# A change to a kernel

A Trainium2 kernel in raw Bass. Each change is traced through the code before it is run; then its result is given, and at the end why.

## The inputs

The reference program's inputs, by name, type and shape:

~~~text
x: float32 [32, 256, 512]
ctx_512: float32 [32, 256, 256]
L0_xattn_Wq: float32 [512, 512]
L0_xattn_bq: float32 [512]
L0_xattn_Wk: float32 [256, 512]
L0_xattn_bk: float32 [512]
L0_xattn_Wv: float32 [256, 512]
L0_xattn_bv: float32 [512]
L0_xattn_gamma: float32 [512]
L0_xattn_beta: float32 [512]
L1_xattn_Wq: float32 [512, 512]
L1_xattn_bq: float32 [512]
L1_xattn_Wk: float32 [256, 512]
L1_xattn_bk: float32 [512]
L1_xattn_Wv: float32 [256, 512]
L1_xattn_bv: float32 [512]
L1_xattn_Wo: float32 [512, 512]
L1_xattn_bo: float32 [512]
~~~

## The kernel

This version passes the check below. Parts that the changes do not touch are left out, as marked.

~~~python
from contextlib import ExitStack
import concourse.bass as bass
from concourse import mybir
F32 = mybir.dt.float32
F32R = mybir.dt.float32r
ALU = mybir.AluOpType
ACT = mybir.ActivationFunctionType
AX_X = mybir.AxisListType.X
P = 128
BANKS = 8
LOWEST = -3.4028235e38
EPS = 1e-6
FRONT = {"xT", "cT", "rb", "y", "s0", "rs", "wc", "pr"}
# ... lines 14 to 24 stand in the diff
    for t in STEADY:
        if t[0] in ("rb", "rs"):
            bank[t] = (turn + 3) % BANKS
        else:
            bank[t] = turn % BANKS
            turn += 1
    for n, t in enumerate(PREP0 + PREP1A + PREP1B + PREP1C):
        bank[t] = n % BANKS
    return bank
BANK = place_banks()
def front_only(order):
    return [t for t in order if t[0] in FRONT]
def insert_after(order, tile, extra):
    at = order.index(tile) + 1
    return order[:at] + extra + order[at:]
FIRST = insert_after(insert_after(insert_after(front_only(STEADY), ("y", 1), PREP1A), ("s0", 1), PREP1B),
                     ("wc", 1), PREP1C)
FIRST = PREP0 + FIRST
LAST = [t for t in STEADY if t[0] not in FRONT]
class Iteration:
    def __init__(self, pairs, known, j=None):
        self.pairs, self.known, self.j = pairs, known, j
        self.front = j is not None or known < pairs
        self.back = j is not None or known > 0
        self.parity = known % 2
    def times(self, per, plus):
        return self.known * per + plus if self.j is None else self.j * (2 * per) + (self.known * per + plus)
# ... lines 52 to 63 left out
def two_cross_attentions(nc, x, ctx, wq0, bq0, wk0, bk0, wv0, bv0, gamma, beta,
                         wq1, bq1, wk1, bk1, wv1, bv1, wo1, bo1, out):
    S, T, D = x.shape
    M, C = ctx.shape[1:]
    PAIRS = S // 2
    KD, KC = D // P, C // P
    J = 2 * T // P
    RT, RM = T // P, M // P
    SCALE = float(D) ** -0.5
# ... lines 73 to 76 left out
    with ExitStack() as whole:
        def sb(name, shape, dt=F32, scope=whole):
            return scope.enter_context(nc.sbuf_tensor(name, shape, dt))
        def pair(name, shape, scope=whole):
            return sb(name + "_hi", shape, F32R, scope), sb(name + "_lo", shape, F32R, scope)
        def sem(name):
            return whole.enter_context(nc.semaphore(name))
        psum = [whole.enter_context(nc.psum_tensor(f"bank{b}", [P, 512], F32)) for b in range(BANKS)]
        ident = sb("ident", [P, P])
        ones_r = sb("ones_r", [P, P], F32R)
# ... lines 87 to 100 stand in the diff
        Y = pair("y", [P, KC, J * P])
        E0 = sb("e0", [P, 2, RM, T])
        N = sb("n", [P, J, D])
        RS = sb("rs", [P, J * P], F32R)
        prod = [sb("prod0", [P, D]), sb("prod1", [P, D])]
        r0 = sb("r0", [P, J])
        r0s = sb("r0s", [P, J])
        RB = sb("rb", [P, J * P])
# ... lines 109 to 117 left out
        with ExitStack() as stage0:
            wq0_sb = sb("wq0_sb", [P, KD, D], scope=stage0)
            wk0_sb = sb("wk0_sb", [P, KC, D], scope=stage0)
            wv0_sb = sb("wv0_sb", [P, KC, D], scope=stage0)
            wqT0 = sb("wqT0", [P, KD, D], scope=stage0)
            wkT0 = sb("wkT0", [P, KD, C], scope=stage0)
            bv0_b = sb("bv0_b", [P, D], scope=stage0)
            bv0_hi = sb("bv0_hi", [P, D], F32R, scope=stage0)
        CT_odd, CN_odd = pair("cT_odd", [P, KC, J * P]), pair("cn_odd", [P, J, C])
        W = pair("w", [P, 2, RM, T])
        WC = pair("wc", [P, 2, KC, T])
# ... lines 129 to 135 stand in the diff
            wv1_sb = sb("wv1_sb", [P, KC, D], scope=stage1)
# ... lines 137 to 142 stand in the diff
        PC = pair("pc", [P, 2, KC, T])
        E1 = sb("e1", [P, 2, RT, M])
        R = sb("r", [P, J, D])
        filled = [sem(f"filled{b}") for b in range(BANKS)]
        emptied = [sem(f"emptied{b}") for b in range(BANKS)]
        x_loaded = [sem("x_even_loaded"), sem("x_odd_loaded")]
        ctx_loaded = sem("ctx_loaded")
# ... lines 150 to 159 stand in the diff
        r0_ready, r0s_ready, exp0_ready = sem("r0_ready"), sem("r0s_ready"), sem("exp0_ready")
        mx0_ready, neg0_ready, rinv0_ready = sem("mx0_ready"), sem("neg0_ready"), sem("rinv0_ready")
        bv0_rounded, bv0_zeroed, bv0_ready = sem("bv0_rounded"), sem("bv0_zeroed"), sem("bv0_ready")
        rs_hi_ready = sem("rs_hi_ready")
        stats_ready, mv_ready = sem("stats_ready"), sem("mv_ready")
        var_ready, rstd_ready, n_ready = sem("var_ready"), sem("rstd_ready"), sem("n_ready")
        prod_ready, r1_ready = sem("prod_ready"), sem("r1_ready")
        mx1_ready, top1_ready, neg1_ready, rinv1_ready = (sem("mx1_ready"), sem("top1_ready"),
                                                          sem("neg1_ready"), sem("rinv1_ready"))
        scaled_ready, resid_ready = sem("scaled_ready"), sem("resid_ready")
        block = whole.enter_context(nc.Block())
        def at(tile):
            return psum[BANK[tile]]
        def wait_filled(eng, it, name, k=0):
            eng.wait_ge(filled[BANK[name, k]], it.fill((name, k)))
        def wait_emptied(eng, it, name, k=0):
            eng.wait_ge(emptied[BANK[name, k]], it.fill((name, k)))
# ... lines 177 to 184 left out
        def _(sp):
            def known_early(it, value):
                if it.j is not None:
                    sp.compute_val(value)
                return value
            def rows_of(t, start):
                return t[bass.ds(start, J * P), :].rearrange("(j p) d -> p j d", p=P)
            def by_partition(v):
# ... lines 193 to 207 stand in the diff
            def iteration(it):
                more = it.j is not None or it.known < PAIRS - 1
                if more:
                    upcoming = known_early(it, it.times(J * P, J * P))
                    cT_filled = known_early(it, it.fill(("cT", KC - 1)))
# ... lines 213 to 217 left out
                if more:
                    if it.back:
                        sp.wait_ge(n_ready, n_made)
                    sp.dma_start(XN[1 - it.parity][:], rows_of(x_rows, upcoming))\
                        .then_inc(x_loaded[1 - it.parity], 16)
                    sp.wait_ge(filled[BANK["cT", KC - 1]], cT_filled)
                    sp.wait_ge(cn_lo, cn_cut)
                    sp.dma_start(ctxn[:], rows_of(ctx_rows, upcoming)).then_inc(ctx_loaded, 16)
                if it.back:
                    for j in range(J):
                        sp.wait_ge(emptied[BANK["out", j]], out_made[j])
                    sp.dma_start(rows_of(out_rows, finished), R[:]).then_inc(rows_in_or_stored, 16)
            run(sp, iteration)
            sp.wait_ge(rows_in_or_stored, 16 * (ROWS + PAIRS))
        @block.tensor
        def _(pe):
            def begin(it, name, k=0):
                n = it.fill((name, k))
                if it.j is not None or n > 1:
                    pe.wait_ge(emptied[BANK[name, k]], n - 1)
                return at((name, k))
            def end(mm, name, k=0):
                mm.then_inc(filled[BANK[name, k]], 1)
            def passes(w, m):
                return ((w[0], m[0]), (w[0], m[1]), (w[1], m[0]))
            def product(dst, terms, last=True, first=True):
                for n, (w, m) in enumerate(terms):
                    mm = pe.matmul(dst, w, m, start=first and n == 0, stop=last and n == len(terms) - 1)
                return mm
            def transposes(it, name, k, blocks):
                dst = begin(it, name, k)
                for n, src in enumerate(blocks):
# ... lines 250 to 257 stand in the diff
                    wait_emptied(pe, it, f"wkT{L}", h)
                for g in range(KD // 2):
                    dst = begin(it, f"wqk{L}", g)
                    for h in range(2):
                        k = 2 * g + h
# ... lines 263 to 276 stand in the diff
                for e in range(KD):
                    transposes(it, "wqT0", e, [wq0_sb[:, k, e * P:(e + 1) * P] for k in range(KD)])
                pe.wait_ge(loaded["wk0"], 16)
# ... lines 280 to 315 stand in the diff
                pe.wait_ge(x_loaded[it.parity], it.loads())
                for k in range(KD):
                    transposes(it, "xT", k, [xn[:, j, k * P:(k + 1) * P] for j in range(J)])
                pe.wait_ge(ctx_loaded, it.times(16, 16))
                for c in range(KC):
                    transposes(it, "cT", c, [ctxn[:, j, c * P:(c + 1) * P] for j in range(J)])
            def transpose_n(it):
                pe.wait_ge(n_ready, it.times(J, 0))
                for k in range(KD):
                    transposes(it, "nT", k, [N[:, j, k * P:(k + 1) * P] for j in range(J)])
            def project(it, name, source, wqk, src):
                dst = [begin(it, name, c) for c in range(KC)]
                for k in range(KD):
                    wait_emptied(pe, it, source, k)
                    for c in range(KC):
                        w = [h[:, k, c * P:(c + 1) * P] for h in wqk]
                        mm = product(dst[c][:], passes(w, [h[:, k, :] for h in src]),
                                     first=k == 0, last=k == KD - 1)
                        if k == KD - 1:
# ... lines 335 to 341 stand in the diff
                    wait_emptied(pe, it, "y", c)
                for c in range(KC):
                    wait_emptied(pe, it, "cT", c)
                for b in range(2):
                    dst = begin(it, "s0", b)
                    for mt in range(RM):
                        m0 = b * M + mt * P
                        part = dst[:, mt * T:(mt + 1) * T]
                        terms = []
# ... lines 351 to 353 left out
                        mm = product(part, terms)
                    end(mm, "s0", b)
            def scores1(it):
                ct = CT[1 - it.parity]
                for c in range(KC):
                    wait_emptied(pe, it, "y1", c)
                for b in range(2):
                    dst = begin(it, "s1", b)
                    for tt in range(RT):
                        t0 = b * T + tt * P
                        terms = []
# ... lines 365 to 367 left out
                        mm = product(dst[:, tt * M:(tt + 1) * M], terms)
                    end(mm, "s1", b)
            def weigh(it, name, b, cn, probs):
                dst = begin(it, name, b)
                for ct in range(KC):
                    terms = []
# ... lines 374 to 376 left out
                    mm = product(dst[:, ct * T:(ct + 1) * T], terms)
                end(mm, name, b)
            def weigh0(it, b):
                pe.wait_ge(w_lo, it.times(2 * RM, (b + 1) * RM))
                if b == 0:
                    pe.wait_ge(cn_lo, it.times(1, 1))
# ... lines 383 to 386 left out
            def transpose_probs(it, b):
                wait_emptied(pe, it, "s1", b)
                transposes(it, "pt", b, [E1[:, b, tt, mt * P:(mt + 1) * P] for mt in range(RM) for tt in range(RT)])
            def apply(it, name, source, j, left, right):
                b, tt = divmod(j, RT)
                if tt == 0:
                    wait_emptied(pe, it, source, b)
                dst = begin(it, name, j)
                terms = []
                for ct in range(KC):
                    terms += passes([h[:, b, ct, tt * P:(tt + 1) * P] for h in left], [h[:, ct, :] for h in right])
                if name == "pr":
                    if j == 0:
                        wait_emptied(pe, it, "rs")
                    terms.append((RS[:, j * P:(j + 1) * P], bv0_rows[:]))
                end(product(dst[:], terms), name, j)
            def iteration(it):
                begin_it = it.j is None and it.known == 0
# ... lines 405 to 424 left out
                if begin_it:
                    prepare1c(it)
                if it.back:
                    scores1(it)
                if it.front:
# ... lines 430 to 446 stand in the diff
            run(pe, iteration)
        @block.scalar
        def _(act):
            def round_bank(it, name, k, dst, bias=None, scale=None):
                wait_filled(act, it, name, k)
                if bias is not None:
                    i = act.activation(dst, at((name, k))[:], ACT.Identity, bias=bias)
                elif scale is not None:
                    i = act.activation(dst, at((name, k))[:], ACT.Copy, scale=scale)
                else:
                    i = act.activation(dst, at((name, k))[:], ACT.Copy)
                i.then_inc(hi[name] if name in hi else prep_hi, 1)
            def prep_copy(it, name, k, dst, scale=1.0):
                wait_filled(act, it, name, k)
                src = at((name, k))[:, 0:dst.free_size()] if len(dst.shape) == 2 else at((name, k))[:]
# ... lines 462 to 467 stand in the diff
                for g in range(2):
                    prep_copy(it, "wkT0", g, two(wkT0, g))
                act.wait_ge(loaded["wv0"], 16)
                act.activation(WV0[0][:], wv0_sb[:], ACT.Copy).then_inc(wv0_hi, 1)
                act.wait_ge(rows_in_or_stored, 16 * ROWS)
                act.activation(bv0_hi[:], bv0_b[:], ACT.Copy).then_inc(bv0_rounded, 1)
                act.wait_ge(bv0_rounded, 1)
                act.wait_ge(bv0_zeroed, 1)
# ... lines 476 to 491 stand in the diff
                    prep_copy(it, "wkT1", g, two(wkT1, g))
# ... lines 493 to 502 stand in the diff
            def softmax0(it):
                for b in range(2):
                    act.wait_ge(neg0_ready, it.times(2, b + 1))
                    for mt in range(RM):
                        q = b * RM + mt
                        e = act.activation(E0[:, b, mt, :], E0[:, b, mt, :], ACT.Exp,
                                           bias=neg0[:, q:q + 1], accum_out=sum0[:, q:q + 1])
                    e.then_inc(exp0_ready, 1)
                for b in range(2):
                    act.wait_ge(rinv0_ready, it.times(2, b + 1))
                    for mt in range(RM):
                        q = b * RM + mt
                        act.activation(W[0][:, b, mt, :], E0[:, b, mt, :], ACT.Copy,
                                       scale=rinv0[:, q:q + 1]).then_inc(hi["w"], 1)
            def softmax1(it):
                for b in range(2):
                    act.wait_ge(neg1_ready, it.times(2, b - 1))
                    for tt in range(RT):
                        q = b * RT + tt
# ... lines 522 to 529 stand in the diff
            def halves(t, b):
                return t[:, b].rearrange("p k t -> p (k t)")
            def iteration(it):
                begin_it = it.j is None and it.known == 0
                if begin_it:
                    prepare0(it)
                if it.front:
# ... lines 537 to 540 left out
                    act.wait_ge(ctx_loaded, it.times(16, 16))
                    act.activation(CN[it.parity][0][:], ctxn[:], ACT.Copy).then_inc(hi["cn"], 1)
                    for c in range(KC):
                        round_bank(it, "y", c, Y[0][:, c, :], bias=ccol[0][:, c:c + 1])
                if begin_it:
                    prepare1a(it)
                if it.back:
                    for k in range(KD):
# ... lines 549 to 559 stand in the diff
                    for b in range(2):
                        round_bank(it, "wc", b, halves(WC[0], b))
                    wait_filled(act, it, "rs")
                    act.activation(RS[:], at(("rs", 0))[:], ACT.Copy).then_inc(rs_hi_ready, 1)
                if begin_it:
                    prepare1c(it)
                if it.back:
                    softmax1(it)
                    for b in range(2):
                        round_bank(it, "pt", b, halves(PT[0], b))
                    for b in range(2):
                        round_bank(it, "pc", b, halves(PC[0], b))
# ... lines 572 to 578 stand in the diff
                if bias is not None:
                    i = dve.scalar_tensor_tensor(dst, src, bias, high.bitcast(F32), ALU.add, ALU.subtract)
# ... lines 581 to 594 stand in the diff
                dve.tensor_tensor(bv0_rows[row, :], bv0_b[row, :], bv0_hi[row, :].bitcast(F32), ALU.subtract)\
# ... lines 596 to 614 stand in the diff
                   .then_inc(emptied[BANK["bo1", 0]], 1)
                wait_emptied(dve, it, "bo1")
                dve.tensor_tensor(beta_b[:], beta_b[:], bo1_b[:], ALU.add).then_inc(beta_ready, 1)
            def row_terms0(it):
# ... lines 619 to 625 stand in the diff
                    dve.tensor_tensor_reduce(RB[:], XN[it.parity][:, j, :], u_b[0][:], 1.0, 0.0, ALU.mult,
                                             ALU.add, r0[:, j:j + 1]).then_inc(r0_ready, 1)
                dve.wait_ge(r0_ready, it.times(J, J))
                dve.tensor_scalar(r0s[:], r0[:], ccol[0][:, KC:KC + 1], None, ALU.add).then_inc(r0s_ready, 1)
            def maxima0(it):
                for b in range(2):
                    if b == 0:
                        wait_emptied(dve, it, "rb")
                    wait_filled(dve, it, "s0", b)
                    dve.memset(waited[:, b:b + 1], 0.0)
                    for mt in range(RM):
# ... lines 637 to 640 left out
                        i.then_inc(*((emptied[BANK["s0", b]], 1) if mt == RM - 1 else (mx0_ready, 1)))
                    dve.wait_ge(mx0_ready, it.times(2, b + 1))
                    wait_emptied(dve, it, "s0", b)
                    q = slice(b * RM, (b + 1) * RM)
                    dve.tensor_scalar(neg0[:, q], mx0[:, q], -1.0, None, ALU.mult).then_inc(neg0_ready, 1)
            def maxima1(it):
                s = ccol[1][:, KC:KC + 1]
                dve.wait_ge(r1_ready, it.times(J, 0))
                for b in range(2):
                    wait_filled(dve, it, "s1", b)
                    q = slice(b * RT, (b + 1) * RT)
                    dve.tensor_reduce(mx1[:, q], at(("s1", b))[:].rearrange("p (t m) -> p t m", t=RT), AX_X,
                                      ALU.max).then_inc(mx1_ready, 1)
                    dve.wait_ge(mx1_ready, it.times(2, b - 1))
                    dve.scalar_tensor_tensor(top1[:, q], r1[:, q], s, mx1[:, q], ALU.add, ALU.add)\
                       .then_inc(top1_ready, 1)
                    dve.wait_ge(top1_ready, it.times(2, b - 1))
                    dve.scalar_tensor_tensor(neg1[:, q], r1[:, q], s, top1[:, q], ALU.add, ALU.subtract)\
                       .then_inc(neg1_ready, 1)
            def normalise0(it):
                for b in range(2):
                    dve.wait_ge(exp0_ready, it.times(2, b + 1))
                    q = slice(b * RM, (b + 1) * RM)
                    dve.reciprocal(rinv0[:, q], sum0[:, q]).then_inc(rinv0_ready, 1)
                for b in range(2):
                    for mt in range(RM):
                        q = b * RM + mt
                        dve.wait_ge(hi["w"], it.times(2 * RM, q + 1))
# ... lines 669 to 671 left out
            def norm_and_output(it):
                xn = XN[it.parity]
                def add(j):
                    wait_filled(dve, it, "pr", j)
                    dve.tensor_tensor(xn[:, j, :], at(("pr", j))[:], xn[:, j, :], ALU.add)\
                       .then_inc(emptied[BANK["pr", j]], 1)
                def statistics(j):
                    wait_emptied(dve, it, "pr", j)
                    dve.bn_stats(stats[:, j, :], xn[:, j, :]).then_inc(stats_ready, 1)
                def aggregate(b):
                    for j in range(b * RT, (b + 1) * RT):
                        dve.bn_aggr(mv[:, j, :], stats[:, j, :]).then_inc(mv_ready, 1)
                    dve.wait_ge(mv_ready, it.times(J, (b + 1) * RT))
                    q = slice(b * RT, (b + 1) * RT)
                    dve.tensor_scalar(var_eps[:, q], mv[:, q, 1], EPS, None, ALU.add).then_inc(var_ready, 1)
                def normalise(j):
                    dve.wait_ge(rstd_ready, it.times(2, j // RT + 1))
                    dve.tensor_scalar(N[:, j, :], xn[:, j, :], mv[:, j, 0:1], rstd[:, j:j + 1], ALU.subtract,
                                      ALU.mult).then_inc(n_ready, 1)
                def output(j):
                    wait_filled(dve, it, "out", j)
                    dve.wait_ge(resid_ready, it.times(J, j + 1 - J))
                    dve.scalar_tensor_tensor(R[:, j, :], at(("out", j))[:], rinv1[:, j:j + 1], R[:, j, :],
                                             ALU.mult, ALU.add).then_inc(emptied[BANK["out", j]], 1)
                def cut_pc(b):
                    low(it, "pc", b, halves(PC[1], b), halves(PC[0], b), per=2, back=1)
                def cut_pt(b):
                    low(it, "pt", b, halves(PT[1], b), halves(PT[0], b), per=2, back=1)
                if it.front:
                    add(0)
# ... lines 702 to 741 stand in the diff
                begin_it = it.j is None and it.known == 0
                if begin_it:
                    prepare0(it)
                if it.front:
                    for k in range(KD):
# ... lines 747 to 751 left out
                        low(it, "y", c, Y[1][:, c, :], Y[0][:, c, :], bias=ccol[0][:, c:c + 1], per=KC)
                if begin_it:
                    prepare1a(it)
                if it.back:
                    for k in range(KD):
# ... lines 757 to 762 stand in the diff
                if it.back:
                    for c in range(KC):
                        low(it, "y1", c, Y1[1][:, c, :], Y1[0][:, c, :], bias=ccol[1][:, c:c + 1], per=KC, back=1)
                if it.front:
                    for b in range(2):
                        low(it, "wc", b, halves(WC[1], b), halves(WC[0], b), per=2)
                    dve.wait_ge(rs_hi_ready, it.times(1, 1))
                    q = slice(32, 64)
                    dve.tensor_tensor(RS[q, :], at(("rs", 0))[q, :], RS[q, :].bitcast(F32), ALU.subtract)\
                       .then_inc(emptied[BANK["rs", 0]], 1)
# ... lines 773 to 779 left out
        def _(pool):
# ... lines 781 to 788 left out
            def cut_ctx(it):
                pool.wait_ge(hi["cn"], it.times(1, 1))
                pool.tensor_tensor(CN[it.parity][1][:], ctxn[:], CN[it.parity][0][:].bitcast(F32), ALU.subtract)\
                    .then_inc(cn_lo, 1)
            def rstds(it):
                for b in range(2):
                    pool.wait_ge(var_ready, it.times(2, b + 1))
                    q = slice(b * RT, (b + 1) * RT)
                    pool.tensor_tensor(rstd[:, q], var_eps[:, q], minus_half[:, q], ALU.pow).then_inc(rstd_ready, 1)
            def row_products(it):
                for j in range(J):
                    pool.wait_ge(n_ready, it.times(J, j + 1 - J))
                    if j >= 2:
                        pool.wait_ge(r1_ready, it.times(J, j - 1 - J))
                    pool.tensor_tensor(prod[j % 2][:], N[:, j, :], u_b[1][:], ALU.mult).then_inc(prod_ready, 1)
            def residual(it):
                pool.wait_ge(rows_in_or_stored, it.times(16, 16 * (ROWS - 1)))
                for j in range(J):
                    pool.tensor_tensor(R[:, j, :], N[:, j, :], gamma_b[:], ALU.mult).then_inc(scaled_ready, 1)
                for j in range(J):
                    pool.wait_ge(scaled_ready, it.times(J, j + 1 - J))
                    pool.tensor_tensor(R[:, j, :], R[:, j, :], beta_b[:], ALU.add).then_inc(resid_ready, 1)
# ... lines 811 to 844 left out
~~~

## The check

Each version is built for the chip and then run in the instruction-level simulator with its race detector on. The run must end, and the outputs must be finite and agree with the reference within bounds. A version can fail by a data race, a semaphore race, a deadlock, NaN or inf, wrong values, a read of memory that it has not written, or a refusal by the build. The simulator fills memory that was never written with NaN and refuses most reads of bytes that still belong to an earlier tile.

## Change 1, to the kernel above

~~~diff
--- before.py
+++ after.py
@@ -14,11 +14,11 @@
 def tiles(name, n):
     return [(name, k) for k in range(n)]
 STEADY = (tiles("xT", 4) + tiles("cT", 2) + tiles("y", 2) + tiles("nT", 4) + tiles("rb", 1) + tiles("s0", 2)
-          + tiles("y1", 2) + tiles("wc", 2) + tiles("rs", 1) + tiles("s1", 2) + tiles("pr", 3) + tiles("pt", 2)
-          + [("pr", 3)] + tiles("pc", 2) + tiles("out", 4))
-PREP0 = tiles("wqT0", 4) + tiles("wkT0", 2) + tiles("wqk0", 2) + tiles("u0", 1) + tiles("c0", 1)
-PREP1A = tiles("q1b", 1) + tiles("wqT1", 4) + tiles("wkT1", 2) + tiles("wvT1", 2)
-PREP1B = tiles("wqk1", 2) + tiles("u1", 1) + tiles("c1", 1)
+          + tiles("y1", 2) + tiles("wc", 2) + tiles("rs", 1) + tiles("s1", 2) + tiles("pr", 2) + tiles("pt", 2)
+          + [("pr", 2), ("pc", 0), ("pr", 3), ("pc", 1)] + tiles("out", 4))
+PREP0 = tiles("wqT0", 4) + tiles("wkT0", 2) + tiles("wqk0", 2) + tiles("u0", 1)
+PREP1A = tiles("wqT1", 4) + tiles("wkT1", 2) + tiles("wvT1", 2)
+PREP1B = tiles("wqk1", 2) + tiles("q1", 1) + tiles("u1", 1)
 PREP1C = tiles("wvo", 2) + tiles("bo1", 1)
 def place_banks():
     bank, turn = {}, 0
@@ -87,14 +87,14 @@
         WQK = [pair("wqk0", [P, KD, C]), pair("wqk1", [P, KD, C])]
         WV0 = pair("wv0", [P, KC, D])
         WVO = pair("wvo", [P, KC, D])
+        terms = [sb("terms0", [P, KD + KC + 1]), sb("terms1", [P, KD + KC + 1])]
+        ccol = [t[:, KD:KD + KC + 1] for t in terms]
         u_b = [sb("u0_b", [P, D]), sb("u1_b", [P, D])]
-        ccol = [sb("c0", [P, KC + 1]), sb("c1", [P, KC + 1])]
         bv0_rows = sb("bv0_rows", [P, D], F32R)
         gamma_b = sb("gamma_b", [P, D])
         beta_b = sb("beta_b", [P, D])
-        col = sb("col", [P, 7, KD])
-        BQ0, BK0, GAMMA, BETA, BQ1, BK1, BV1 = range(7)
-        q1b = sb("q1b", [P, KD])
+        gamma_col, bv1_col = sb("gamma_col", [P, KD]), sb("bv1_col", [P, KD])
+        gscale = sb("gscale", [P, KD])
         XN = [sb("x_even", [P, J, D]), sb("x_odd", [P, J, D])]
         ctxn = sb("ctxn", [P, J, C])
         XT = pair("xT", [P, KD, J * P])
@@ -129,7 +129,6 @@
         CT, CN = [CT_even, CT_odd], [CN_even, CN_odd]
         with ExitStack() as stage1:
             wq1_sb = sb("wq1_sb", [P, KD, D], scope=stage1)
-            wq1g = sb("wq1g", [P, KD, D], scope=stage1)
             wqT1 = sb("wqT1", [P, KD, D], scope=stage1)
             wk1_sb = sb("wk1_sb", [P, KC, D], scope=stage1)
             wkT1 = sb("wkT1", [P, KD, C], scope=stage1)
@@ -137,6 +136,12 @@
             wvT1 = sb("wvT1", [P, KD, C], scope=stage1)
             wo1_sb = sb("wo1_sb", [P, KD, D], scope=stage1)
             bo1_b = sb("bo1_b", [P, D], scope=stage1)
+            bq0_b = sb("bq0_b", [P, D], scope=stage1)
+            bk0_b = sb("bk0_b", [P, D], scope=stage1)
+            bq1_b = sb("bq1_b", [P, D], scope=stage1)
+            bk1_b = sb("bk1_b", [P, D], scope=stage1)
+            betaq = sb("betaq", [P, KD], scope=stage1)
+            dots = [sb(f"dots{n}", [P, KD + KC + 1], scope=stage1) for n in range(2)]
         NT = pair("nT", [P, KD, J * P])
         Y1 = pair("y1", [P, KC, J * P])
         PT = pair("pt", [P, 2, RM, T])
@@ -150,10 +155,11 @@
         ROWS = 4
         rows_in_or_stored = sem("rows_in_or_stored")
         loaded = {n: sem(f"{n}_loaded") for n in
-                  ("wq0", "wk0", "wv0", "cols", "wq1", "wk1", "wv1", "wo1")}
+                  ("wq0", "wk0", "wv0", "rows0", "rows1", "cols", "wq1", "wk1", "wv1", "wo1")}
         ident_ready, consts_ready, zeroed = sem("ident_ready"), sem("consts_ready"), sem("zeroed")
-        wv0_hi, wv0_ready, gamma_scaled = sem("wv0_rounded"), sem("wv0_ready"), sem("gamma_scaled")
-        q1b_ready, beta_mid, beta_ready = sem("q1b_ready"), sem("beta_mid"), sem("beta_ready")
+        wv0_hi, wv0_ready, gscale_ready = sem("wv0_rounded"), sem("wv0_ready"), sem("gscale_ready")
+        dots_ready, u_ready, c_ready = sem("dots_ready"), sem("u_ready"), sem("c_ready")
+        beta_ready = sem("beta_ready")
         prep_hi = sem("prep_hi")
         hi = {n: sem(f"{n}_hi_ready") for n in ("xT", "cT", "cn", "y", "w", "wc", "nT", "y1", "pt", "pc")}
         cn_lo, w_lo = sem("cn_lo_ready"), sem("w_lo_ready")
@@ -193,15 +199,19 @@
                 return v.rearrange("(k p) -> p k", p=P)
             sp.dma_start(wq0_sb[:], wq0.rearrange("(k p) e -> p k e", p=P)).then_inc(loaded["wq0"], 16)
             sp.dma_start(wk0_sb[:], wk0.rearrange("(k p) e -> p k e", p=P)).then_inc(loaded["wk0"], 16)
-            with nc.allow_non_contiguous_dma("a few bias vectors, one element per partition"):
-                for n, v in enumerate((bq0, bk0, gamma, beta, bq1, bk1, bv1)):
-                    sp.dma_start(col[:, n, :], by_partition(v)).then_inc(loaded["cols"], 16)
+            for t, v in ((bq0_b, bq0), (bk0_b, bk0)):
+                sp.dma_start(t[:], v.partition_broadcast(P)).then_inc(loaded["rows0"], 16)
             sp.dma_start(XN[0][:], rows_of(x_rows, 0)).then_inc(x_loaded[0], 16)
             sp.dma_start(ctxn[:], rows_of(ctx_rows, 0)).then_inc(ctx_loaded, 16)
             sp.dma_start(wv0_sb[:], wv0.rearrange("(k p) e -> p k e", p=P)).then_inc(loaded["wv0"], 16)
             for t, v in ((bv0_b, bv0), (gamma_b, gamma), (beta_b, beta), (bo1_b, bo1)):
                 sp.dma_start(t[:], v.partition_broadcast(P)).then_inc(rows_in_or_stored, 16)
             sp.dma_start(wq1_sb[:], wq1.rearrange("(k p) e -> p k e", p=P)).then_inc(loaded["wq1"], 16)
+            for t, v in ((bq1_b, bq1), (bk1_b, bk1)):
+                sp.dma_start(t[:], v.partition_broadcast(P)).then_inc(loaded["rows1"], 16)
+            with nc.allow_non_contiguous_dma("two vectors, one element per partition"):
+                for t, v in ((gamma_col, gamma), (bv1_col, bv1)):
+                    sp.dma_start(t[:], by_partition(v)).then_inc(loaded["cols"], 16)
             sp.dma_start(wk1_sb[:], wk1.rearrange("(k p) e -> p k e", p=P)).then_inc(loaded["wk1"], 16)
             sp.dma_start(wv1_sb[:], wv1.rearrange("(k p) e -> p k e", p=P)).then_inc(loaded["wv1"], 16)
             sp.dma_start(wo1_sb[:], wo1.rearrange("(k p) e -> p k e", p=P)).then_inc(loaded["wo1"], 16)
@@ -250,8 +260,6 @@
                     mm = pe.transpose(dst[:, n * P:(n + 1) * P], src, ident[:])
                 end(mm, name, k)
             def weight_products(it, L, wqT, wkT):
-                bq = col[:, BQ0, :] if L == 0 else q1b[:]
-                bk = col[:, BK0 if L == 0 else BK1, :]
                 for h in range(KD):
                     wait_emptied(pe, it, f"wqT{L}", h)
                 for h in range(KC):
@@ -263,14 +271,8 @@
                         mm = product(dst[:, h * C:(h + 1) * C],
                                      [(wqT[:, e, k * P:(k + 1) * P], wkT[:, e, :]) for e in range(KD)])
                     end(mm, f"wqk{L}", g)
-                dst = begin(it, f"u{L}")
-                end(product(dst[:, :D], [(bk[:, e:e + 1].to_broadcast([P, P]), wqT[:, e, :])
-                                         for e in range(KD)]), f"u{L}")
-                dst = begin(it, f"c{L}")
-                for c in range(KC):
-                    product(dst[:, c:c + 1], [(wkT[:, e, c * P:(c + 1) * P], bq[:, e:e + 1]) for e in range(KD)])
-                end(product(dst[:, KC:KC + 1], [(bk[:, e:e + 1].to_broadcast([P, P]), bq[:, e:e + 1])
-                                                for e in range(KD)]), f"c{L}")
+            def spread(it, name, columns):
+                transposes(it, name, 0, [columns[:, k:k + 1].to_broadcast([P, P]) for k in range(KD)])
             def prepare0(it):
                 pe.wait_ge(ident_ready, 2)
                 pe.wait_ge(loaded["wq0"], 16)
@@ -280,36 +282,36 @@
                 for g in range(2):
                     transposes(it, "wkT0", g, [wk0_sb[:, c, e * P:(e + 1) * P]
                                                for e in (2 * g, 2 * g + 1) for c in range(KC)])
-                pe.wait_ge(loaded["cols"], 16 * 7)
                 weight_products(it, 0, wqT0, wkT0)
+                pe.wait_ge(u_ready, 1)
+                spread(it, "u0", terms[0])
             def prepare1a(it):
-                pe.wait_ge(loaded["wq1"], 16)
-                dst = begin(it, "q1b")
-                for h in range(KD):
-                    mm = product(dst[:, h:h + 1], [(wq1_sb[:, k, h * P:(h + 1) * P], col[:, BETA, k:k + 1])
-                                                   for k in range(KD)])
-                end(mm, "q1b")
-                pe.wait_ge(gamma_scaled, KD)
-                for e in range(KD):
-                    transposes(it, "wqT1", e, [wq1g[:, k, e * P:(e + 1) * P] for k in range(KD)])
-                for name, t, arrived in (("wkT1", wk1_sb, "wk1"), ("wvT1", wv1_sb, "wv1")):
+                for name, t, arrived in (("wqT1", wq1_sb, "wq1"), ("wkT1", wk1_sb, "wk1"), ("wvT1", wv1_sb, "wv1")):
                     pe.wait_ge(loaded[arrived], 16)
-                    for g in range(2):
-                        transposes(it, name, g, [t[:, c, e * P:(e + 1) * P]
-                                                 for e in (2 * g, 2 * g + 1) for c in range(KC)])
+                    if name == "wqT1":
+                        for e in range(KD):
+                            transposes(it, name, e, [t[:, k, e * P:(e + 1) * P] for k in range(KD)])
+                    else:
+                        for g in range(2):
+                            transposes(it, name, g, [t[:, c, e * P:(e + 1) * P]
+                                                     for e in (2 * g, 2 * g + 1) for c in range(KC)])
             def prepare1b(it):
-                wait_emptied(pe, it, "q1b")
                 weight_products(it, 1, wqT1, wkT1)
+                pe.wait_ge(dots_ready, (KD + KC + 1) + KD + KD)
+                spread(it, "q1", betaq)
+                pe.wait_ge(u_ready, 2)
+                spread(it, "u1", terms[1])
             def prepare1c(it):
                 for g in range(2):
                     wait_emptied(pe, it, "wvT1", g)
                 pe.wait_ge(loaded["wo1"], 16)
+                pe.wait_ge(loaded["cols"], 16 * 2)
                 for c in range(KC):
                     dst = begin(it, "wvo", c)
                     end(product(dst[:, :D], [(wvT1[:, h, c * P:(c + 1) * P], wo1_sb[:, h, :])
                                              for h in range(KD)]), "wvo", c)
                 dst = begin(it, "bo1")
-                end(product(dst[:, :D], [(col[:, BV1, h:h + 1].to_broadcast([P, P]), wo1_sb[:, h, :])
+                end(product(dst[:, :D], [(bv1_col[:, h:h + 1].to_broadcast([P, P]), wo1_sb[:, h, :])
                                          for h in range(KD)]), "bo1")
             def transpose_inputs(it):
                 xn = XN[it.parity]
@@ -335,7 +337,7 @@
                             end(mm, name, c)
             def spread_r0(it):
                 pe.wait_ge(r0s_ready, it.times(1, 1))
-                transposes(it, "rb", 0, [r0s[:, j:j + 1].to_broadcast([P, P]) for j in range(J)])
+                spread(it, "rb", r0s)
             def scores0(it):
                 ct = CT[it.parity]
                 for c in range(KC):
@@ -430,17 +432,18 @@
                     if begin_it:
                         pe.wait_ge(wv0_ready, 1)
                         pe.wait_ge(bv0_ready, 3)
-                    for j in range(J - 1):
-                        apply(it, "pr", "wc", j, WC, WV0)
+                    apply(it, "pr", "wc", 0, WC, WV0)
+                    apply(it, "pr", "wc", 1, WC, WV0)
                 if it.back:
                     transpose_probs(it, 0)
                     transpose_probs(it, 1)
-                if it.front:
-                    apply(it, "pr", "wc", J - 1, WC, WV0)
-                if it.back:
-                    for b in range(2):
+                for b in range(2):
+                    if it.front:
+                        apply(it, "pr", "wc", 2 + b, WC, WV0)
+                    if it.back:
                         wait_emptied(pe, it, "pt", b)
                         weigh(it, "pc", b, CN[1 - it.parity], PT)
+                if it.back:
                     for j in range(J):
                         apply(it, "out", "pc", j, PC, WVO)
             pe.wait_ge(consts_ready, 2)
@@ -462,6 +465,11 @@
                 act.activation(dst, src, ACT.Copy, scale=scale).then_inc(emptied[BANK[name, k]], 1)
             def two(t, g):
                 return t[:, 2 * g:2 * g + 2, :].rearrange("p k c -> p (k c)")
+            def round_weights(it, L, k, scale):
+                g, h = divmod(k, 2)
+                wait_filled(act, it, f"wqk{L}", g)
+                act.activation(WQK[L][0][:, k, :], at((f"wqk{L}", g))[:, h * C:(h + 1) * C], ACT.Copy,
+                               scale=scale).then_inc(prep_hi, 1)
             def prepare0(it):
                 for e in range(KD):
                     prep_copy(it, "wqT0", e, wqT0[:, e, :])
@@ -476,16 +484,10 @@
                 for row in (0, 32):
                     act.activation(bv0_rows[row:row + 1, :], bv0_hi[row:row + 1, :].bitcast(F32), ACT.Copy)\
                        .then_inc(bv0_ready, 1)
-                for g in range(KD // 2):
-                    round_bank(it, "wqk0", g, two(WQK[0][0], g), scale=SCALE)
-                prep_copy(it, "u0", 0, u_b[0][:], SCALE)
-                prep_copy(it, "c0", 0, ccol[0][:], SCALE)
+                for k in range(KD):
+                    round_weights(it, 0, k, SCALE)
+                prep_copy(it, "u0", 0, u_b[0][:])
             def prepare1a(it):
-                act.wait_ge(loaded["cols"], 16 * 7)
-                act.wait_ge(loaded["wq1"], 16)
-                for k in range(KD):
-                    act.activation(wq1g[:, k, :], wq1_sb[:, k, :], ACT.Copy,
-                                   scale=col[:, GAMMA, k:k + 1]).then_inc(gamma_scaled, 1)
                 for e in range(KD):
                     prep_copy(it, "wqT1", e, wqT1[:, e, :])
                 for g in range(2):
@@ -493,10 +495,10 @@
                 for g in range(2):
                     prep_copy(it, "wvT1", g, two(wvT1, g))
             def prepare1b(it):
-                for g in range(KD // 2):
-                    round_bank(it, "wqk1", g, two(WQK[1][0], g), scale=SCALE)
-                prep_copy(it, "u1", 0, u_b[1][:], SCALE)
-                prep_copy(it, "c1", 0, ccol[1][:], SCALE)
+                act.wait_ge(gscale_ready, 1)
+                for k in range(KD):
+                    round_weights(it, 1, k, gscale[:, k:k + 1])
+                prep_copy(it, "u1", 0, u_b[1][:])
             def prepare1c(it):
                 for c in range(KC):
                     round_bank(it, "wvo", c, WVO[0][:, c, :])
@@ -522,8 +524,8 @@
                         e = act.activation(E1[:, b, tt, :], at(("s1", b))[:, tt * M:(tt + 1) * M], ACT.Exp,
                                            bias=neg1[:, q:q + 1], accum_out=sum1[:, q:q + 1])
                     e.then_inc(emptied[BANK["s1", b]], 1)
-            def row_terms(it):
-                for j in range(J):
+            def row_terms(it, blocks):
+                for j in blocks:
                     act.wait_ge(prod_ready, it.times(J, j + 1 - J))
                     act.activation(prod[j % 2][:], prod[j % 2][:], ACT.Copy,
                                    accum_out=r1[:, j:j + 1]).then_inc(r1_ready, 1)
@@ -549,11 +551,14 @@
                         round_bank(it, "nT", k, NT[0][:, k, :])
                 if it.front:
                     prep_copy(it, "rb", 0, RB[:])
+                if it.back:
+                    row_terms(it, (0, 1))
+                if it.front:
                     softmax0(it)
                 if begin_it:
                     prepare1b(it)
                 if it.back:
-                    row_terms(it)
+                    row_terms(it, (2, 3))
                     for c in range(KC):
                         round_bank(it, "y1", c, Y1[0][:, c, :], bias=ccol[1][:, c:c + 1])
                 if it.front:
@@ -572,7 +577,7 @@
             run(act, iteration)
         @block.vector
         def _(dve):
-            rounded = {"prep": 0}
+            rounded = {"prep": 0, "dots": 0}
             def low(it, name, k, dst, high, bias=None, scale=None, per=0, back=0):
                 dve.wait_ge(hi[name], it.times(per, k + 1 - back * per))
                 src = at((name, k))[:]
@@ -581,14 +586,44 @@
                 else:
                     i = dve.tensor_tensor(dst, src, high.bitcast(F32), ALU.subtract)
                 i.then_inc(emptied[BANK[name, k]], 1)
-            def prep_low(it, name, k, dst, high, scale):
-                rounded["prep"] += 1
+            def low_weights(it, name, k, parts, bank_parts, scales):
+                rounded["prep"] += len(parts)
                 dve.wait_ge(prep_hi, rounded["prep"])
-                dve.scalar_tensor_tensor(dst, at((name, k))[:], scale, high.bitcast(F32), ALU.mult,
-                                         ALU.subtract).then_inc(emptied[BANK[name, k]], 1)
-            def two(t, g):
-                return t[:, 2 * g:2 * g + 2, :].rearrange("p k c -> p (k c)")
+                for (high, lo), src, scale in zip(parts, bank_parts, scales):
+                    i = dve.scalar_tensor_tensor(lo, src, scale, high.bitcast(F32), ALU.mult, ALU.subtract)
+                i.then_inc(emptied[BANK[name, k]], 1)
+            def low_wqk(it, L, scale_of):
+                for g in range(KD // 2):
+                    bank = at((f"wqk{L}", g))
+                    low_weights(it, f"wqk{L}", g, [[h[:, 2 * g + n, :] for h in WQK[L]] for n in range(2)],
+                                [bank[:, n * C:(n + 1) * C] for n in range(2)],
+                                [scale_of(2 * g + n) for n in range(2)])
+            def dot(dst, a, b):
+                n = rounded["dots"]
+                rounded["dots"] += 1
+                if n >= J:
+                    dve.wait_ge(dots_ready, n - J + 1)
+                i = dve.tensor_tensor_reduce(N[:, n % J, :], a, b, 1.0, 0.0, ALU.mult, ALU.add, dst)
+                i.then_inc(dots_ready, 1)
+            def dots_done():
+                dve.wait_ge(dots_ready, rounded["dots"])
+            def wq_bk(L, wq, bk):
+                for k in range(KD):
+                    dot(dots[L][:, k:k + 1], wq[:, k, :], bk[:])
+            def wk_bq(L, wk, bq, bk):
+                for c in range(KC):
+                    dot(dots[L][:, KD + c:KD + c + 1], wk[:, c, :], bq[:])
+                dot(dots[L][:, KD + KC:], bk[:], bq[:])
+                dots_done()
+                dve.tensor_scalar(ccol[L], dots[L][:, KD:], SCALE, None, ALU.mult).then_inc(c_ready, 1)
             def prepare0(it):
+                dve.wait_ge(loaded["rows0"], 16 * 2)
+                dve.wait_ge(loaded["wk0"], 16)
+                wk_bq(0, wk0_sb, bq0_b, bk0_b)
+                dve.wait_ge(loaded["wq0"], 16)
+                wq_bk(0, wq0_sb, bk0_b)
+                dots_done()
+                dve.tensor_scalar(terms[0][:, :KD], dots[0][:, :KD], SCALE, None, ALU.mult).then_inc(u_ready, 1)
                 dve.wait_ge(bv0_rounded, 1)
                 dve.wait_ge(bv0_zeroed, 1)
                 row = slice(64, 65)
@@ -596,19 +631,32 @@
                    .then_inc(bv0_ready, 1)
                 dve.wait_ge(wv0_hi, 1)
                 dve.tensor_tensor(WV0[1][:], wv0_sb[:], WV0[0][:].bitcast(F32), ALU.subtract).then_inc(wv0_ready, 1)
-                for g in range(KD // 2):
-                    prep_low(it, "wqk0", g, two(WQK[0][1], g), two(WQK[0][0], g), SCALE)
+                low_wqk(it, 0, lambda k: SCALE)
             def prepare1a(it):
-                wait_filled(dve, it, "q1b")
-                dve.wait_ge(loaded["cols"], 16 * 7)
-                dve.tensor_tensor(q1b[:], at(("q1b", 0))[:, 0:KD], col[:, BQ1, :], ALU.add)\
-                   .then_inc(emptied[BANK["q1b", 0]], 1)
+                dve.wait_ge(loaded["cols"], 16 * 2)
+                dve.tensor_scalar(gscale[:], gamma_col[:], SCALE, None, ALU.mult).then_inc(gscale_ready, 1)
+                dve.wait_ge(loaded["wq1"], 16)
+                dve.wait_ge(loaded["rows1"], 16 * 2)
+                wq_bk(1, wq1_sb, bk1_b)
+                dots_done()
+                dve.wait_ge(gscale_ready, 1)
+                dve.tensor_tensor(terms[1][:, :KD], dots[1][:, :KD], gscale[:], ALU.mult).then_inc(u_ready, 1)
+            def beta_wq1(it):
+                dve.wait_ge(rows_in_or_stored, 16 * ROWS)
+                for e in range(KD):
+                    wait_emptied(dve, it, "wqT1", e)
+                    dot(betaq[:, e:e + 1], wqT1[:, e, :], beta_b[:])
+                dots_done()
             def prepare1b(it):
-                for g in range(KD // 2):
-                    prep_low(it, "wqk1", g, two(WQK[1][1], g), two(WQK[1][0], g), SCALE)
+                low_wqk(it, 1, lambda k: gscale[:, k:k + 1])
+                wait_filled(dve, it, "q1")
+                dve.tensor_tensor(bq1_b[:], at(("q1", 0))[:], bq1_b[:], ALU.add).then_inc(emptied[BANK["q1", 0]], 1)
+                wait_emptied(dve, it, "q1")
+                dve.wait_ge(loaded["wk1"], 16)
+                wk_bq(1, wk1_sb, bq1_b, bk1_b)
             def prepare1c(it):
                 for c in range(KC):
-                    prep_low(it, "wvo", c, WVO[1][:, c, :], WVO[0][:, c, :], 1.0)
+                    low_weights(it, "wvo", c, [[h[:, c, :] for h in WVO]], [at(("wvo", c))[:]], [1.0])
                 wait_filled(dve, it, "bo1")
                 dve.wait_ge(rows_in_or_stored, 16 * ROWS)
                 dve.tensor_tensor(bo1_b[:], at(("bo1", 0))[:, 0:D], bo1_b[:], ALU.add)\
@@ -619,7 +667,6 @@
                 dve.wait_ge(x_loaded[it.parity], it.loads())
                 if it.j is None and it.known == 0:
                     wait_emptied(dve, it, "u0")
-                    wait_emptied(dve, it, "c0")
                 for j in range(J):
                     if it.j is not None or it.known or j:
                         dve.wait_ge(r0_ready, it.times(J, j))
@@ -702,40 +749,44 @@
                     statistics(0)
                     add(1)
                     statistics(1)
-                    dve.wait_ge(stats_ready, it.times(J, RT))
-                    add(2)
-                    aggregate(0)
                 if it.back:
                     cut_pt(0)
                     cut_pt(1)
                     wait_emptied(dve, it, "s1", 1)
                     dve.reciprocal(rinv1[:], sum1[:]).then_inc(rinv1_ready, 1)
                 if it.front:
-                    add(3)
+                    dve.wait_ge(stats_ready, it.times(J, RT))
+                    add(2)
+                    aggregate(0)
                     statistics(2)
                 if it.back:
                     cut_pc(0)
-                if it.front:
-                    statistics(3)
-                if it.back:
-                    cut_pc(1)
                 if it.front:
                     if it.back:
                         wait_filled(dve, it, "nT", KD - 1)
                         dve.wait_ge(scaled_ready, it.times(J, 0))
                     normalise(0)
-                    dve.wait_ge(stats_ready, it.times(J, J))
                     normalise(1)
-                    aggregate(1)
-                if it.back:
+                    add(3)
+                    statistics(3)
+                if it.back:
+                    cut_pc(1)
                     dve.wait_ge(rinv1_ready, it.times(1, 0))
                     output(0)
                 if it.front:
+                    dve.wait_ge(stats_ready, it.times(J, J))
+                    if it.back:
+                        output(1)
+                    aggregate(1)
+                if it.back:
+                    if not it.front:
+                        output(1)
+                    output(2)
+                if it.front:
                     normalise(2)
                     normalise(3)
                 if it.back:
-                    for j in range(1, J):
-                        output(j)
+                    output(3)
             def halves(t, b):
                 return t[:, b].rearrange("p k t -> p (k t)")
             def iteration(it):
@@ -757,6 +808,9 @@
                         low(it, "nT", k, NT[1][:, k, :], NT[0][:, k, :], per=KD, back=1)
                 if it.front:
                     maxima0(it)
+                if begin_it:
+                    beta_wq1(it)
+                if it.front:
                     normalise0(it)
                 if begin_it:
                     prepare1b(it)
~~~

### Trace

1. Hunks in order.
- STEADY and PREP lists: pr2, pc0, pr3, pc1 interleave; tiles c0, q1b and c1 go, q1 comes.
- SBUF: `terms`, `ccol` as views of it, `gamma_col`, `bv1_col`, `gscale`; `wq1g` leaves stage1; `bq0_b`, `bk0_b`, `bq1_b`, `bk1_b`, `betaq`, `dots` enter it.
- Semaphores: rows0, rows1, gscale_ready, dots_ready, u_ready, c_ready.
- DMA: four row broadcasts, two column vectors.
- PE: `spread`, new prepare0/1a/1b, pr/pc order.
- ACT: `round_weights`, row_terms split.
- DVE: `dot`, `wk_bq`, `wq_bk`, `beta_wq1`, `low_weights`, order in norm_and_output.

2. Shapes. `tiles("xT", 4)`, `tiles("cT", 2)` and four pr tiles give KD=4, KC=2, J=4. D=512, C=256, and J·P=512 gives T=256, RT=2. RM=2 follows from the two-blocks-per-bank s0. `spread` loops KD where r0s has J columns; both are 4.

3. Banks. PREP: wqT0 0-3, wkT0 4-5, wqk0 6-7, u0 0, wqT1 1-4, wkT1 5-6, wvT1 7,0, wqk1 1-2, q1 3, u1 4, wvo 5-6, bo1 7. STEADY: xT 0-3, cT 4-5, y 6-7, nT 0-3, rb 7, s0 4-5, y1 6-7, wc 0-1, rs 5, s1 2-3, pr0-1 4-5, pt 6-7, pr2 0, pc0 1, pr3 2, pc1 3, out 4-7. PE order at the tail is pr0, pr1, pt0, pt1, pr2, pc0, pr3, pc1, out, the list's order. Previous tenants are wc0 for pr2, wc1 for pc0, s1 for pr3 and pc1, pr0-1 and pt for out. Each is emptied by work that does not need the new tenant. In FIRST, u1 in bank 4 follows s0_0, emptied by maxima0.

4. Is stage memory still live when reused? Stage0 is 32768 bytes, and CT_odd, CN_odd, W and WC are 4 × 8192 = 32768, so stage1 starts clear of it. Stage1 is now 51200 bytes plus betaq and dots (72 bytes unpadded); NT, Y1, PT, PC, E1 and R need 53248. Counted from stage1's start, the peak is unmoved. R lies over bk0_b, bq1_b, bk1_b, betaq and dots; E1 over bo1_b and bq0_b. All of these overlays are written in back iterations from data derived from N. DVE makes N after prepare1b and prepare1c, and PE's read of betaq precedes `wait_filled(dve, it, "q1")`. The guard is the n_ready chain, though Pool's iteration order is left out.

5. dots_ready. Layer 0: wk_bq 3, wq_bk 4, total 7. prepare1a adds 4 = 11, beta_wq1 4 = 15, wk_bq 3 = 18. PE waits for `(KD + KC + 1) + KD + KD` = 15, exactly when betaq is complete. Scratch N slot n%4: n=4 waits 1, n=7 waits 4, n=17 waits 14, so each slot's earlier write is finished. Each `dots_done` covers the accumulators before use, and the last one covers normalise's overwrite of N.

6. c_ready is incremented but no changed line waits on it. Is ccol unguarded? For layer 0 the ccol write precedes the u_ready instruction on DVE; the Trainium skill states that VectorE's queue is strict FIFO and that engine-attached increments fire on completion. PE waits u_ready 1, fills u0, ACT copies it, and DVE waits emptied u0. The kernel uses the same inference in softmax0, where exp0_ready on the second Exp covers the first's sum. For layer 1, ccol[1] is written at the end of prepare1b, after u_ready 2, so that semaphore does not help. Its readers are y1 and maxima1 in a back iteration, behind nT, behind n_ready from later DVE instructions. Both are ordered.

7. Values. wq_bk gives, per row k·128+p, the sum over e of wq·bk; times SCALE, and times gamma for layer 1, it is u. wqT1 is unscaled now, so `dot(betaq[:, e:e + 1], wqT1[:, e, :], beta_b[:])` is beta·wq1. Its spread is added to bq1_b, and only then does wk_bq form c1. gamma returns through `gscale[:, k:k + 1]` on the WQK rows, whose partition is the input row. u0 is scaled once, since its prep_copy now uses 1.0. beta_b gains bo1 only later, in prepare1c.

8. prep_hi. ACT increments once per k: 4 for wqk0, 4 for wqk1, 2 for wvo. DVE waits 2, 4, 6, 8, 9, 10. DVE therefore touches a wqk bank only after both ACT reads; emptied fires on the second DVE write. The ACT scale pointer is ready through gscale_ready.

9. First-iteration cycle? DVE runs maxima0, beta_wq1, normalise0, prepare1b. beta_wq1 needs ACT's wqT1 copies, placed before softmax0 on ACT. PE's wait for 15 needs s0, already issued. normalise0 lets softmax0 finish, and ACT then rounds wqk1. PE issues q1 after wqk1 without needing those tiles emptied. u1 needs only s0_0 emptied and u_ready 2. Nothing closes a loop.

10. ACT row_terms (0, 1) ahead of softmax0. prod 0 and 1 need n_ready of the iteration before; prod 2 needs r1 from block 0. Pool must run row_products before rstds, because maxima1 needs r1 ahead of aggregate on DVE. cut_ctx needs only an earlier ACT rounding. Without front, (0, 1) then (2, 3) still covers all four. r1's earlier readers ended before the neg1 waits of the previous softmax1.

11. Tail on DVE in the steady state: cut_pt0-1, add2, aggregate0, cut_pc0, normalise0-1, add3, cut_pc1, output0, output1, aggregate1, output2, normalise2-3, output3. pc0 needs pt0 emptied and pr2 issued; pr3 needs no DVE add. out0 needs pc0 cut, pc1 issued and pr0 emptied, all earlier.
Could output0 before aggregate1 block on resid_ready while Pool sits in rstds at b=1? normalise(0) waited on scaled_ready ahead of aggregate(1) in the kernel before too, so the contiguous residual must precede rstds. Statistics 0-3 precede aggregate1's wait for J. In the last trip the `not it.front` branch gives output 1, 2, 3.

12. Loads. rows0 and rows1 are waited at 32, cols at 32, for two DMAs each: full totals. bq1_b is waited in prepare1a before its in-place add. gamma_col is waited by DVE, bv1_col by PE in prepare1c. wk1 is waited before its dots. The dot operands are fp32 SBUF on VectorE, the same form as row_terms0.

13. Pool's read of u_b[1] still follows ACT's u1 copy: pr0 takes bank 4 after u1, and n_ready follows pr0. Remaining uncertainty is in omitted lines, chiefly Pool's order and any leftover use of removed names. The riskiest new access is the ccol read without a wait on c_ready, closed by `pe.wait_ge(u_ready, 1)` for layer 0 and by the n_ready chain for layer 1. No fault was found; the forecast is that the version passes.

Verdict before the run: it passes the check (chance of passing: 83 in 100).

### Result

The version deadlocked.

~~~text
DeadlockException: Deadlock detected!
simulate(): machine quiescent with 21 timeline(s) still parked — deadlock:
  core 0 I-1768: parked on SemWait { wait: SyncWait { sync_type: semaphore, id: 105, ant_name: Some("filled5"), wait_mode: sem_ge_imm, wait_value: Some(6), wait_reg: None }, receive_overhead_ns: 8 }
  core 0 I-2236: parked on SemWait { wait: SyncWait { sync_type: semaphore, id: 162, ant_name: Some("rs_hi_ready"), wait_mode: sem_ge_imm, wait_value: Some(1), wait_reg: None }, receive_overhead_ns: 7 }
  core 0 I-2859: parked on SemWait { wait: SyncWait { sync_type: semaphore, id: 165, ant_name: Some("var_ready"), wait_mode: sem_ge_imm, wait_value: Some(1), wait_reg: None }, receive_overhead_ns: 35 }
  core 0 I-3039: parked on SemWait { wait: SyncWait { sync_type: semaphore, id: 167, ant_name: Some("n_ready"), wait_mode: sem_ge_reg, wait_value: None, wait_reg: Some("SP_tmp_94") }, receive_overhead_ns: 0 }
[cut]
~~~

## Trying a fix

ACT is parked on `filled5` >= 6, its wait for rs; DVE on `rs_hi_ready`, Pool on `var_ready`, SP on `n_ready`. PE's line is cut. In FIRST, bank 5 holds wkT0-1, cT1, wkT1-0, s0-1, wvo0, rs: wvo0 is fill 5 and rs fill 6. In the printed code rs can only be issued before `prepare1c`, so PE likely waits there for `emptied5` >= 5, which wvo0 alone can supply. ACT and DVE also handle rs before `prepare1c`. The shortened PREP lists moved wvo0 from bank 7 to 5, exposing a list order that was harmless before. The list must put PREP1C after rs, as the engines do; reordering three engines would be larger. The PREP1A and PREP1B insertion points agree with the printed engine order.

~~~diff
--- before.py
+++ after.py
@@ -39,5 +39,5 @@
     return order[:at] + extra + order[at:]
 FIRST = insert_after(insert_after(insert_after(front_only(STEADY), ("y", 1), PREP1A), ("s0", 1), PREP1B),
-                     ("wc", 1), PREP1C)
+                     ("rs", 0), PREP1C)
 FIRST = PREP0 + FIRST
 LAST = [t for t in STEADY if t[0] not in FRONT]
~~~

rs becomes fill 5 of bank 5 and waits only for s0-1; wvo0 becomes fill 6 and waits for DVE's release of rs, which precedes `prepare1c` there. pr1 stays fill 7, and wvo1 and bo1 keep their counts. No memory changes. The remaining risk is a race or deadlock in the reordered tail or the reused N scratch, which the first run never reached; the printed waits appear to cover both. Chance of passing: 88 in 100.

The patched version passed the check.

The run confirms that `("rs", 0)` clears the deadlock and that the rest of the change passes the check; the patched version was not run on a chip. The patch cures the fault and gives up no part of the change: the printed ACT code already takes rs before `prepare1c`. The try took `fill`, whose body is left out, to count along `FIRST`; PE's issue of rs and DVE's call of `prepare1c` also stand in left-out lines. The parked waits and the pass fit what it took them to be. One remark of the try is too wide: the first run did reach the reused N scratch, since DVE stood at `rs_hi_ready`, past all 18 dots. Of the two, only the tail, with its own writes of N, had not run.

## Why change 1 failed

`FIRST` numbers each bank's fills, so it must list a bank's tiles in the order in which the engines use them. Before the change the insertion after `("wc", 1)` was protected because `wvo` and `bo1` held banks 7, 0 and 1, so their order against rs did not matter. A chip would hang as well, because these are the program's own semaphore waits.

The trace in hindsight. Step 3 is the miss. It printed `rs 5` and `wvo 5-6`, then, apart from u1 in bank 4, compared only the tail with the list: "PE order at the tail is pr0, pr1, pt0, pt1, pr2, pc0, pr3, pc1, out, the list's order". It assumed that the prep tiles' places in `FIRST` still matched the issue order after their banks moved.

Step 9's "Nothing closes a loop" is false: its walk stopped at prepare1b and never reached rs and prepare1c. Step 13 put the remaining uncertainty in Pool's order and leftover names, although the tile lists and ACT's order of rs before `prepare1c`, both printed, pointed to the fault. Its forecast of a pass holds only for the patched version. Recounting step 4's byte sums, step 5's dots_ready values and step 8's prep_hi values confirms them.

To carry over. When a change to a tile list shifts bank assignments, recount each shared bank's fills in list order and compare them with every engine's code order, including at unchanged insertion points. An order that was harmless while two tiles had different banks can deadlock once they share one.
